# A change to a kernel

A Trainium2 kernel in Tile for eight cores. Each change is traced through the code before it is run; then its result is given, and at the end why.

## The inputs

From the reference program:

~~~python
kernel_name = 'mk_vit_tower_d2_tok_img512_r4_68f498'
~~~

The reference program's inputs, by name, type and shape, before any split over the cores:

~~~text
x: bfloat16 [64, 3, 64, 64]
L0_tok_W: bfloat16 [128, 768]
L0_tok_b: bfloat16 [128]
L0_attn_W_in: bfloat16 [512, 128]
L0_attn_b_in: bfloat16 [512]
L0_attn_W_out: bfloat16 [128, 256]
L0_attn_b_out: bfloat16 [128]
L0_ffn_Wg: bfloat16 [128, 8]
L0_ffn_W1: bfloat16 [8, 128, 128]
L0_ffn_b1: bfloat16 [8, 128]
L0_ffn_W2: bfloat16 [8, 128, 128]
L0_ffn_b2: bfloat16 [8, 128]
L0_ffn_gamma: bfloat16 [8, 128]
L0_ffn_beta: bfloat16 [8, 128]
L1_attn_Wq: bfloat16 [8, 128, 128]
L1_attn_bq: bfloat16 [8, 128]
L1_attn_Wk: bfloat16 [8, 128, 128]
L1_attn_bk: bfloat16 [8, 128]
L1_attn_Wv: bfloat16 [8, 128, 128]
L1_attn_bv: bfloat16 [8, 128]
L1_attn_Wo: bfloat16 [1024, 128]
L1_ffn_gate_w: bfloat16 [8, 128]
L1_ffn_biases: bfloat16 [8]
L1_ffn_w1: bfloat16 [8, 128, 256]
L1_ffn_w3: bfloat16 [8, 128, 256]
L1_ffn_w2: bfloat16 [8, 256, 128]
L1_ffn_sw1: bfloat16 [128, 256]
L1_ffn_sw3: bfloat16 [128, 256]
L1_ffn_sw2: bfloat16 [256, 128]
~~~

## The kernel

This version passes the check below. Lines that stand in the diff are not repeated here, as marked.

~~~python
import concourse.bass as bass
import concourse.tile as tile
from concourse import mybir
BF = mybir.dt.bfloat16
F32 = mybir.dt.float32
ALU = mybir.AluOpType
ACT = mybir.ActivationFunctionType
AX = mybir.AxisListType
PS = bass.MemoryType.PSUM
CORES = ("core_a", "core_b", "hbm")
def input_shard_spec():
    return {
        "x": (CORES, None, None, None),
        "L1_attn_Wq": (CORES, None, None),
        "L1_attn_bq": (CORES, None),
        "L1_attn_Wk": (CORES, None, None),
        "L1_attn_bk": (CORES, None),
        "L1_attn_Wv": (CORES, None, None),
        "L1_attn_bv": (CORES, None),
        "L1_attn_Wo": (CORES, None),
    }
def kernel(tc, ins, outs):
    nc = tc.nc
    ins = {k: v[tuple(slice(None) for _ in v.shape)] for k, v in ins.items()}
    outs = [v[tuple(slice(None) for _ in v.shape)] for v in outs]
    PE, DVE, SC, GP = nc.tensor, nc.vector, nc.scalar, nc.gpsimd
    from contextlib import ExitStack
    with ExitStack() as es:
        wp = es.enter_context(tc.tile_pool(name="wp", bufs=1))
        sp = es.enter_context(tc.tile_pool(name="sp", bufs=2))
        pres = es.enter_context(tc.tile_pool(name="pres", bufs=1, space=PS))
        ptp = es.enter_context(tc.tile_pool(name="ptp", bufs=2, space=PS))
# ... lines 33 to 54 stand in the diff
            nc.sync.dma_start(t[:], ins["L1_attn_" + n][0])
# ... lines 56 to 109 stand in the diff
        GP.affine_select(out=bmask[:], in_=bmask[:], compare_op=ALU.is_ge, fill=0.0, base=0,
# ... lines 111 to 216 stand in the diff
        allA = W([128, 8, 258], BF, "allA")
        with tc.collective(replica_groups=[list(range(8))], shared_outs=[allA[:]], sems=1) as cc:
# ... lines 219 to 328 stand in the diff
        DVE.tensor_sub(Sm[:], pS[:], m8[:].unsqueeze(2).broadcast_to([128, 8, 16]))
        Ex = sp.tile([128, 8, 16], F32, name="Ex")
        SC.activation(Ex[:], Sm[:], ACT.Exp)
        s8 = sp.tile([128, 8], F32, name="s8")
        DVE.reduce_sum(s8[:], Ex[:], AX.X)
        r8 = sp.tile([128, 8], F32, name="r8")
# ... lines 335 to 365 stand in the diff
        DVE.max(mx[:], lg[:, 0:8])
        mb = sp.tile([128, 8], F32, name="mb4")
# ... lines 368 to 426 stand in the diff
~~~

## The check

Each version is built for the chip and then run in the instruction-level simulator with its race detector on. The run must end, and the outputs must be finite and agree with the reference within bounds. A version can fail by a data race, a semaphore race, a deadlock, NaN or inf, wrong values, a read of memory that it has not written, or a refusal by the build. The simulator fills memory that was never written with NaN and refuses most reads of bytes that still belong to an earlier tile. Tile gives a tile its slot at its first write; tiles of one tag take their slots in the order in which the code first writes them, while other ready work may be reordered; a deadlock over slots is found when the kernel is built.

## Change 1, to the kernel above

~~~diff
--- before.py
+++ after.py
@@ -33,22 +33,29 @@
         pa = es.enter_context(tc.tile_pool(name="pa", bufs=5, space=PS))
         def W(shape, dt, name):
             return wp.tile(shape, dt, name=name)
+        MM = lambda out, lhsT, rhs, start=False, stop=False: PE.matmul(
+            out, lhsT, rhs, start=start, stop=stop, skip_group_check=True)
+        SC.preload_act_table_set("natural_log_exp_and_others")
         x96 = W([96, 1024], BF, "x96")
-        nc.sync.dma_start(x96[:], ins["x"].rearrange("b c (i p) w -> (b c i) (p w)", p=16))
+        xs = ins["x"].rearrange("b c (i p) w -> (b c i) (p w)", p=16)
+        for hh in range(2):
+            nc.sync.dma_start(x96[:, hh * 512:(hh + 1) * 512], xs[:, hh * 512:(hh + 1) * 512])
         tokW = W([128, 768], BF, "tokW")
         nc.scalar.dma_start(tokW[:], ins["L0_tok_W"])
         Win = W([128, 4, 128], BF, "Win")
         nc.sync.dma_start(Win[:], ins["L0_attn_W_in"].rearrange("(c p) d -> p c d", p=128))
         Wout = W([128, 256], BF, "Wout")
-        nc.scalar.dma_start(Wout[:], ins["L0_attn_W_out"])
+        nc.sync.dma_start(Wout[:], ins["L0_attn_W_out"])
         tokb = W([1, 128], BF, "tokb")
-        nc.sync.dma_start(tokb[:], ins["L0_tok_b"].unsqueeze(0))
+        nc.scalar.dma_start(tokb[:], ins["L0_tok_b"].unsqueeze(0))
         bin_ = W([1, 512], BF, "bin_")
-        nc.sync.dma_start(bin_[:], ins["L0_attn_b_in"].unsqueeze(0))
+        nc.scalar.dma_start(bin_[:], ins["L0_attn_b_in"].unsqueeze(0))
         bout = W([1, 128], BF, "bout")
-        nc.sync.dma_start(bout[:], ins["L0_attn_b_out"].unsqueeze(0))
+        nc.scalar.dma_start(bout[:], ins["L0_attn_b_out"].unsqueeze(0))
         Wg = W([128, 8], BF, "Wg")
-        nc.sync.dma_start(Wg[:], ins["L0_ffn_Wg"])
+        nc.scalar.dma_start(Wg[:], ins["L0_ffn_Wg"])
+        W1 = W([128, 8, 128], BF, "W1")
+        nc.sync.dma_start(W1[:], ins["L0_ffn_W1"].rearrange("e d h -> d e h"))
         qkv = {}
         for n in ("Wq", "Wk", "Wv"):
             t = W([128, 128], BF, n)
@@ -56,54 +63,48 @@
             qkv[n] = t
         Wo = W([128, 128], BF, "Wo")
         nc.sync.dma_start(Wo[:], ins["L1_attn_Wo"])
-        bqv = W([1, 256], BF, "bqv")
-        nc.sync.dma_start(bqv[:, 0:128], ins["L1_attn_bq"])
-        nc.sync.dma_start(bqv[:, 128:256], ins["L1_attn_bv"])
-        W1 = W([128, 8, 128], BF, "W1")
-        nc.sync.dma_start(W1[:], ins["L0_ffn_W1"].rearrange("e d h -> d e h"))
         W2 = W([128, 8, 128], BF, "W2")
         nc.sync.dma_start(W2[:], ins["L0_ffn_W2"].rearrange("e h d -> h e d"))
-        b1 = W([1, 1024], BF, "b1")
-        nc.sync.dma_start(b1[:], ins["L0_ffn_b1"].flatten().unsqueeze(0))
-        b2 = W([1, 1024], BF, "b2")
-        nc.sync.dma_start(b2[:], ins["L0_ffn_b2"].flatten().unsqueeze(0))
-        gam = W([1, 1024], BF, "gam")
-        nc.sync.dma_start(gam[:], ins["L0_ffn_gamma"].flatten().unsqueeze(0))
-        rows = W([24, 128], BF, "rows")
-        nc.sync.dma_start(rows[0:8, :], ins["L0_ffn_beta"])
-        nc.sync.dma_start(rows[8:16, :], ins["L0_ffn_gamma"])
-        gb8 = W([8, 128], BF, "gb8")
-        nc.sync.dma_start(gb8[:], ins["L0_ffn_gamma"])
-        bb8 = W([8, 128], BF, "bb8")
-        nc.sync.dma_start(bb8[:], ins["L0_ffn_b2"])
-        gw = W([8, 128], BF, "gw")
-        nc.sync.dma_start(gw[:], ins["L1_ffn_gate_w"])
-        gbias = W([1, 8], BF, "gbias")
-        nc.sync.dma_start(gbias[:], ins["L1_ffn_biases"].unsqueeze(0))
         w1 = W([128, 9, 256], BF, "w1")
         nc.sync.dma_start(w1[:, 8, :], ins["L1_ffn_sw1"])
         nc.sync.dma_start(w1[:, 0:8, :], ins["L1_ffn_w1"].rearrange("e d h -> d e h"))
         w3 = W([128, 9, 256], BF, "w3")
         nc.sync.dma_start(w3[:, 8, :], ins["L1_ffn_sw3"])
         nc.sync.dma_start(w3[:, 0:8, :], ins["L1_ffn_w3"].rearrange("e d h -> d e h"))
-        w2 = W([128, 18, 128], BF, "w2")
-        nc.sync.dma_start(w2[:, 16:18, :], ins["L1_ffn_sw2"].rearrange("(c h) d -> h c d", h=128))
-        nc.sync.dma_start(w2[:, 0:16, :], ins["L1_ffn_w2"].rearrange("e (c h) d -> h (e c) d", h=128))
+        w2 = W([128, 9, 2, 128], BF, "w2")
+        nc.sync.dma_start(w2[:, 8], ins["L1_ffn_sw2"].rearrange("(h c) d -> h c d", c=2))
+        nc.sync.dma_start(w2[:, 0:8], ins["L1_ffn_w2"].rearrange("e (h c) d -> h e c d", c=2))
         idf = W([128, 128], F32, "idf")
         GP.memset(idf[:], 0.0)
         GP.affine_select(out=idf[:], in_=idf[:], compare_op=ALU.not_equal, fill=1.0, base=0,
                          pattern=[[-1, 128]], channel_multiplier=1)
         idb = W([128, 128], BF, "idb")
-        GP.tensor_copy(idb[:], idf[:])
-        ones = W([1, 512], BF, "ones")
+        DVE.tensor_copy(idb[:], idf[:])
+        ones = W([1, 128], BF, "ones")
         DVE.memset(ones[:], 1.0)
-        mhalf = W([128, 8], F32, "mhalf")
-        DVE.memset(mhalf[:], -0.5)
-        sel = W([16, 8, 128], BF, "sel")
-        GP.memset(sel[:], 0.0)
-        GP.affine_select(out=sel[:], in_=sel[:], compare_op=ALU.not_equal, fill=1.0, base=0,
+        eps = W([128, 1], F32, "eps")
+        DVE.memset(eps[:], 1e-5)
+        bqv = W([1, 256], BF, "bqv")
+        GP.dma_start(bqv[:, 0:128], ins["L1_attn_bq"])
+        GP.dma_start(bqv[:, 128:256], ins["L1_attn_bv"])
+        selb = W([9, 8, 128], BF, "selb")
+        GP.memset(selb[:], 0.0)
+        GP.affine_select(out=selb[:], in_=selb[:], compare_op=ALU.not_equal, fill=-1e30, base=0,
                          pattern=[[-1, 8], [0, 128]], channel_multiplier=1)
-        GP.affine_select(out=sel[:], in_=sel[:], compare_op=ALU.not_equal, fill=1.0, base=-8,
+        GP.dma_start(selb[8:9], ins["L0_ffn_b1"].unsqueeze(0))
+        b2 = W([8, 128], BF, "b2")
+        GP.dma_start(b2[:], ins["L0_ffn_b2"])
+        gam = W([8, 128], BF, "gam")
+        GP.dma_start(gam[:], ins["L0_ffn_gamma"])
+        bet = W([8, 128], BF, "bet")
+        GP.dma_start(bet[:], ins["L0_ffn_beta"])
+        gw = W([8, 128], BF, "gw")
+        GP.dma_start(gw[:], ins["L1_ffn_gate_w"])
+        gbias = W([1, 8], BF, "gbias")
+        GP.dma_start(gbias[:], ins["L1_ffn_biases"].unsqueeze(0))
+        oh = W([8, 8, 128], BF, "oh")
+        GP.memset(oh[:], 0.0)
+        GP.affine_select(out=oh[:], in_=oh[:], compare_op=ALU.not_equal, fill=1.0, base=0,
                          pattern=[[-1, 8], [0, 128]], channel_multiplier=1)
         bmask = W([128, 8, 16], BF, "bmask")
         GP.memset(bmask[:], 1.0)
@@ -111,106 +112,113 @@
                          pattern=[[-16, 8], [0, 16]], channel_multiplier=1)
         GP.affine_select(out=bmask[:], in_=bmask[:], compare_op=ALU.is_ge, fill=0.0, base=15,
                          pattern=[[16, 8], [0, 16]], channel_multiplier=-1)
-        def transp(dst, src_list, dt=BF):
-            n = len(src_list)
-            pt = ptp.tile([128, n, 128], BF, name="pt", tag="tp")
-            for i, s in enumerate(src_list):
+        def transp(srcs):
+            pt = ptp.tile([128, len(srcs), 128], BF, name="pt", tag="tp")
+            for i, s in enumerate(srcs):
                 PE.transpose(pt[:, i, 0:s.shape[0]], s, idb[0:s.shape[0], 0:s.shape[0]])
             return pt
+        xr = W([96, 2, 4, 8, 16], BF, "xr")
+        xT = W([128, 2, 3, 128], BF, "xT")
         WT = W([128, 6, 128], BF, "WT")
-        pt = transp(None, [tokW[:, i * 128:(i + 1) * 128] for i in range(6)])
-        SC.copy(WT[:], pt[:])
-        xT = W([128, 6, 128], BF, "xT")
         xv = x96[:].rearrange("p (h y j z) -> p h j y z", h=2, y=8, j=4)
-        xr = W([96, 2, 4, 8, 16], BF, "xr")
         for hh in range(2):
-            for j in range(4):
-                (DVE, GP)[j % 2].tensor_copy(xr[:, hh, j], xv[:, hh, j])
+            DVE.tensor_copy(xr[:, hh], xv[:, hh])
+        res = pres.tile([128, 128], F32, name="res")
+        MM(res[:], ones[:], tokb[:], start=True)
         for hh in range(2):
             px = ptp.tile([128, 4, 96], BF, name="px", tag="tp")
             for j in range(4):
                 PE.transpose(px[:, j, :], xr[:, hh, j].rearrange("p y z -> p (y z)"), idb[0:96, 0:96])
-            src = px[:].rearrange("p j (b c i) -> p c b i j", b=8, c=3)
             for c in range(3):
-                d = xT[:, c * 2 + hh, :].rearrange("p (b i j) -> p b i j", b=8, i=4)
-                (DVE.tensor_copy if hh == 0 else SC.copy)(d, src[:, c])
-        res = pres.tile([128, 128], F32, name="res")
-        PE.matmul(res[:], ones[:, 0:128], tokb[:], start=True, stop=False, skip_group_check=True)
+                d = xT[:, hh, c].rearrange("p (b i j) -> p b i j", b=8, i=4)
+                DVE.tensor_copy(d, px[:].rearrange("p j (b c i) -> p c b i j", b=8, c=3)[:, c])
+        pt = transp([tokW[:, i * 128:(i + 1) * 128] for i in range(6)])
+        SC.copy(WT[:, 0:3], pt[:, 0:3])
+        SC.copy(WT[:, 3:6], pt[:, 3:6])
         for k in range(6):
-            PE.matmul(res[:], xT[:, k, :], WT[:, k, :], start=False, stop=(k == 5), skip_group_check=True)
+            MM(res[:], xT[:, k % 2, k // 2, :], WT[:, k, :], stop=(k == 5))
         WinT = W([128, 4, 128], BF, "WinT")
-        pt = transp(None, [Win[:, i, :] for i in range(4)])
-        SC.copy(WinT[:], pt[:])
-        WoutT = W([128, 2, 128], BF, "WoutT")
-        pt = transp(None, [Wout[:, i * 128:(i + 1) * 128] for i in range(2)])
+        pt = transp([Win[:, i, :] for i in range(4)])
+        SC.mul(WinT[:, 0:2], pt[:, 0:2], 2.0)
+        SC.copy(WinT[:, 2:4], pt[:, 2:4])
+        bin2 = W([1, 512], BF, "bin2")
+        DVE.tensor_scalar(bin2[:, 0:256], bin_[:, 0:256], 2.0, None, ALU.mult)
+        DVE.tensor_copy(bin2[:, 256:512], bin_[:, 256:512])
+        WoutT = W([128, 2, 128], F32, "WoutT")
+        pt = transp([Wout[:, i * 128:(i + 1) * 128] for i in range(2)])
         SC.mul(WoutT[:], pt[:], 0.25)
-        def layernorm(n, want_lo=True):
+        def rsqrt(out, var):
+            n = var.shape[1]
+            l = sp.tile([128, n], F32, name="lnv")
+            SC.activation(l[:], var, ACT.Ln, bias=eps[:])
+            SC.activation(out, l[:], ACT.Exp, scale=-0.5)
+        def layernorm(n, src, want_lo=True):
             st = sp.tile([128, 6], F32, name="st" + n)
-            DVE.bn_stats(st[:], res[:])
+            DVE.bn_stats(st[:], src)
             mv = sp.tile([128, 2], F32, name="mv" + n)
             DVE.bn_aggr(mv[:], st[:])
-            ve = sp.tile([128, 1], F32, name="ve" + n)
-            DVE.tensor_scalar_add(ve[:], mv[:, 1:2], 1e-5)
             rs = sp.tile([128, 1], F32, name="rs" + n)
-            GP.tensor_tensor(rs[:], ve[:], mhalf[:, 0:1], ALU.pow)
+            rsqrt(rs[:], mv[:, 1:2])
+            xc = sp.tile([128, 128], F32, name="xc" + n)
+            DVE.tensor_scalar(xc[:], src, mv[:, 0:1], None, ALU.subtract)
             xh = sp.tile([128, 128], F32, name="xh" + n)
-            DVE.tensor_scalar(xh[:], res[:], mv[:, 0:1], rs[:], ALU.subtract, ALU.mult)
+            DVE.tensor_scalar(xh[:], xc[:], rs[:], None, ALU.mult)
             pt = ptp.tile([128, 128], F32, name="ptx", tag="tp")
             PE.transpose(pt[:], xh[:], idf[:])
             hi = sp.tile([128, 128], BF, name="hi" + n)
-            SC.copy(hi[:], pt[:])
+            DVE.tensor_copy(hi[:], pt[:])
             lo = None
             if want_lo:
                 lo = sp.tile([128, 128], BF, name="lo" + n)
                 DVE.tensor_sub(lo[:], pt[:], hi[:])
             return hi, lo
-        hi, lo = layernorm("1")
+        pg = pa.tile([128, 256], F32, name="pg", tag="a")
         ph = pa.tile([128, 256], F32, name="ph", tag="a")
-        pg = pa.tile([128, 256], F32, name="pg", tag="a")
         for c in (2, 3, 0, 1):
             o = (ph if c < 2 else pg)[:, (c % 2) * 128:(c % 2 + 1) * 128]
-            PE.matmul(o, bin_[:, c * 128:(c + 1) * 128], ones[:, 0:128], start=True, stop=False, skip_group_check=True)
-            PE.matmul(o, WinT[:, c, :], hi[:], start=False, stop=False, skip_group_check=True)
-            PE.matmul(o, WinT[:, c, :], lo[:], start=False, stop=True, skip_group_check=True)
+            MM(o, bin2[:, c * 128:(c + 1) * 128], ones[:], start=(c % 2 == 0))
+        hi, lo = layernorm("1", res[:])
+        SC.preload_act_table_set("exp_and_others")
+        for cs in ((2, 3), (0, 1)):
+            for t in (hi, lo):
+                for c in cs:
+                    o = (ph if c < 2 else pg)[:, (c % 2) * 128:(c % 2 + 1) * 128]
+                    MM(o, WinT[:, c, :], t[:], stop=(t is lo))
+        MM(res[:], ones[:], bout[:])
         tg = sp.tile([128, 256], F32, name="tg")
         SC.activation(tg[:], pg[:], ACT.Tanh, scale=0.5)
         th = sp.tile([128, 256], F32, name="th")
-        SC.activation(th[:], ph[:], ACT.Tanh, scale=0.5)
+        SC.activation(th[:], ph[:], ACT.Tanh, scale=0.25)
+        SC.preload_act_table_set("natural_log_exp_and_others")
         r2 = sp.tile([128, 256], F32, name="r2")
-        DVE.tensor_scalar(r2[:], ph[:], 0.0, 2.0, ALU.max, ALU.mult)
+        DVE.tensor_scalar(r2[:], ph[:], 0.0, 1.0, ALU.max, ALU.add)
         ga = sp.tile([128, 256], F32, name="ga")
         DVE.tensor_scalar(ga[:], tg[:], -0.5, 0.5, ALU.mult, ALU.add)
-        DVE.memset(ga[:, 0:256:16], 0.0)
-        t1 = sp.tile([128, 256], F32, name="t1")
-        GP.tensor_scalar(t1[:], tg[:], 1.0, None, ALU.add)
+        GP.memset(ga[:, 0:256:16], 0.0)
         u = sp.tile([128, 256], F32, name="u")
-        DVE.scalar_tensor_tensor(u[:], th[:], 0.0, r2[:], ALU.min, ALU.add)
         gb = sp.tile([128, 256], F32, name="gb")
-        DVE.scalar_tensor_tensor(gb[:], u[:], 1.0, t1[:], ALU.add, ALU.mult)
-        H = sp.tile([128, 256], F32, name="H")
-        DVE.tensor_tensor_scan(H[:], ga[:], gb[:], 0.0, ALU.mult, ALU.add)
-        Hh = sp.tile([128, 256], BF, name="Hh")
-        DVE.tensor_copy(Hh[:], H[:])
-        Hl = sp.tile([128, 256], BF, name="Hl")
-        DVE.tensor_sub(Hl[:], H[:], Hh[:])
-        PE.matmul(res[:], ones[:, 0:128], bout[:], start=False, stop=False, skip_group_check=True)
-        for t in (Hh, Hl):
-            for c in range(2):
-                PE.matmul(res[:], t[:, c * 128:(c + 1) * 128], WoutT[:, c, :], start=False,
-                          stop=(t is Hl and c == 1), skip_group_check=True)
-        pt = transp(None, [qkv["Wq"][:], qkv["Wk"][:], qkv["Wv"][:]])
+        H = [sp.tile([128, 128], F32, name="H%d" % c) for c in range(2)]
+        sl = [slice(0, 128), slice(128, 256)]
+        for c in range(2):
+            DVE.scalar_tensor_tensor(u[:, sl[c]], th[:, sl[c]], 0.0, r2[:, sl[c]], ALU.min, ALU.add)
+        for c in range(2):
+            DVE.scalar_tensor_tensor(gb[:, sl[c]], tg[:, sl[c]], 1.0, u[:, sl[c]], ALU.add, ALU.mult)
+        for c in range(2):
+            DVE.tensor_tensor_scan(H[c][:], ga[:, sl[c]], gb[:, sl[c]], 0.0, ALU.mult, ALU.add)
+            MM(res[:], H[c][:], WoutT[:, c, :], stop=(c == 1))
+        pt = transp([qkv["Wq"][:], qkv["Wk"][:], qkv["Wv"][:]])
         qkvT = W([128, 3, 128], BF, "qkvT")
         SC.copy(qkvT[:], pt[:])
         pb = ptp.tile([128, 2, 2], BF, name="pb", tag="tp")
         PE.transpose(pb[:, 0, 0:1], bqv[:, 0:128], idb[0:1, 0:1])
         PE.transpose(pb[:, 1, 0:1], bqv[:, 128:256], idb[0:1, 0:1])
         bT = W([128, 2, 1], BF, "bT")
-        DVE.tensor_copy(bT[:], pb[:, :, 0:1])
+        SC.copy(bT[:], pb[:, :, 0:1])
         pAM = pa.tile([128, 258], F32, name="pAM", tag="a")
-        PE.matmul(pAM[:, 0:128], qkvT[:, 0, :], qkvT[:, 1, :], start=True, stop=True, skip_group_check=True)
-        PE.matmul(pAM[:, 128:129], qkvT[:, 1, :], bT[:, 0, :], start=True, stop=True, skip_group_check=True)
-        PE.matmul(pAM[:, 129:257], qkvT[:, 2, :], Wo[:], start=True, stop=True, skip_group_check=True)
-        PE.matmul(pAM[:, 257:258], Wo[:], bT[:, 1, :], start=True, stop=True, skip_group_check=True)
+        MM(pAM[:, 0:128], qkvT[:, 0, :], qkvT[:, 1, :], start=True)
+        MM(pAM[:, 128:129], qkvT[:, 1, :], bT[:, 0, :], start=True)
+        MM(pAM[:, 129:257], qkvT[:, 2, :], Wo[:], start=True)
+        MM(pAM[:, 257:258], Wo[:], bT[:, 1, :], start=True, stop=True)
         mineA = W([128, 258], BF, "mineA")
         SC.mul(mineA[:, 0:129], pAM[:, 0:129], 128.0 ** -0.5)
         SC.copy(mineA[:, 129:258], pAM[:, 129:258])
@@ -219,110 +227,112 @@
             (recv,) = cc.sems
             cc.remote_dma_broadcast_einops(allA[:], mineA[:], remote_sem=recv, repeat="R p f -> S p R f")
             cc.wait_inc(recv, 16, acquire=[allA[:]])
-        W2g = W([128, 8, 128], BF, "W2g")
-        for hf in range(2):
-            pgm = pa.tile([128, 512], F32, name="pgm", tag="a")
-            PE.matmul(pgm[:], ones[:, 0:128], gam[:, hf * 512:(hf + 1) * 512], start=True, stop=True)
-            DVE.tensor_mul(W2g[:, hf * 4:(hf + 1) * 4, :], W2[:, hf * 4:(hf + 1) * 4, :],
-                           pgm[:].rearrange("p (e d) -> p e d", e=4))
-        gb2 = W([8, 128], BF, "gb2")
-        GP.tensor_mul(gb2[:], gb8[:], bb8[:])
-        nc.sync.dma_start(rows[16:24, :], gb2[:])
-        hi, lo = layernorm("2")
+        hi, lo = layernorm("2", res[:])
+        ph4 = [pa.tile([128, 2, 2, 128], F32, name="ph4", tag="a") for _ in range(4)]
         pl = ptp.tile([128, 8], F32, name="pl", tag="tp")
-        PE.matmul(pl[:], hi[:], Wg[:], start=True, stop=False)
-        PE.matmul(pl[:], lo[:], Wg[:], start=False, stop=True)
-        hT = W([128, 8, 128], BF, "hT")
-        for hf in range(2):
-            pm = pa.tile([128, 512], F32, name="pm", tag="a")
-            for i in range(4):
-                e = hf * 4 + i
-                o = pm[:, i * 128:(i + 1) * 128]
-                PE.matmul(o, b1[:, e * 128:(e + 1) * 128], ones[:, 0:128], start=True, stop=False, skip_group_check=True)
-                PE.matmul(o, W1[:, e, :], hi[:], start=False, stop=True, skip_group_check=True)
-            d = hT[:, hf * 4:(hf + 1) * 4, :].rearrange("p e t -> p (e t)")
-            if hf == 0:
-                SC.activation(d, pm[:], ACT.Relu)
-            else:
-                DVE.tensor_scalar_max(d, pm[:], 0.0)
+        MM(pl[:], hi[:], Wg[:], start=True)
+        MM(pl[:], lo[:], Wg[:], stop=True)
+        hib = hi[:].unsqueeze(1).broadcast_to([128, 2, 128])
+        for e in range(8):
+            MM(ph4[e // 2][:, e % 2], W1[:, e, :], hib, start=(e % 2 == 0))
         lg = sp.tile([128, 8], F32, name="lg")
         DVE.tensor_copy(lg[:], pl[:])
         mx = sp.tile([128, 8], F32, name="mx")
         DVE.max(mx[:], lg[:])
-        df = sp.tile([128, 1], F32, name="df")
-        DVE.tensor_sub(df[:], mx[:, 0:1], mx[:, 1:2])
-        tt = sp.tile([128, 1], F32, name="tt")
-        SC.activation(tt[:], df[:], ACT.Tanh, scale=0.5)
-        g12 = sp.tile([128, 2], F32, name="g12")
-        DVE.tensor_scalar(g12[:, 0:1], tt[:], 0.5, 0.5, ALU.mult, ALU.add)
-        DVE.tensor_scalar(g12[:, 1:2], tt[:], -0.5, 0.5, ALU.mult, ALU.add)
-        c0 = sp.tile([128, 8], F32, name="c0")
-        DVE.tensor_scalar(c0[:], lg[:], mx[:, 0:1], g12[:, 0:1], ALU.is_equal, ALU.mult)
-        c1 = sp.tile([128, 8], F32, name="c1")
-        DVE.tensor_scalar(c1[:], lg[:], mx[:, 1:2], g12[:, 1:2], ALU.is_equal, ALU.mult)
-        cw = sp.tile([128, 8], F32, name="cw")
-        DVE.tensor_add(cw[:], c0[:], c1[:])
-        st8 = W([128, 8, 6], F32, "st8")
-        mv8 = W([128, 8, 2], F32, "mv8")
+        lgb = lg[:].unsqueeze(1).broadcast_to([128, 2, 8])
+        mxb = mx[:, 0:2].unsqueeze(2).broadcast_to([128, 2, 8])
+        ne = sp.tile([128, 2, 8], BF, name="ne")
+        DVE.tensor_tensor(ne[:], lgb, mxb, ALU.not_equal)
+        pn = ptp.tile([8, 2, 128], BF, name="pn", tag="tp")
+        for k in range(2):
+            PE.transpose(pn[:, k, :], ne[:, k, :], idb[:])
+        mT = W([9, 2, 128], BF, "mT")
+        GP.memset(mT[:], 1.0)
+        DVE.tensor_copy(mT[0:8], pn[:])
+        for e in range(8):
+            MM(ph4[e // 2][:, e % 2], selb[:, e, :], mT[:], stop=True)
+        dm = sp.tile([128, 1], F32, name="dm")
+        DVE.tensor_sub(dm[:], mx[:, 1:2], mx[:, 0:1])
+        ed = sp.tile([128, 1], F32, name="ed")
+        SC.activation(ed[:], dm[:], ACT.Exp)
+        e1 = sp.tile([128, 1], F32, name="e1")
+        GP.tensor_scalar(e1[:], ed[:], 1.0, None, ALU.add)
+        g = sp.tile([128, 2], F32, name="g")
+        DVE.reciprocal(g[:, 0:1], e1[:])
+        GP.tensor_tensor(g[:, 1:2], g[:, 0:1], ed[:], ALU.mult)
+        oT = sp.tile([8, 2, 128], BF, name="oT")
+        GP.tensor_scalar(oT[:], mT[0:8], -1.0, 1.0, ALU.mult, ALU.add)
+        hT = [W([128, 2, 2, 128], BF, "hT%d" % i) for i in range(4)]
+        for i in range(4):
+            if i % 2 == 0:
+                SC.activation(hT[i][:], ph4[i][:], ACT.Relu)
+            else:
+                DVE.tensor_scalar_max(hT[i][:], ph4[i][:], 0.0)
+        py = pa.tile([128, 2, 128], F32, name="py", tag="a")
+        for k in range(2):
+            MM(py[:, k, :], oT[:, k, :], b2[:], start=(k == 0))
+        for e in range(8):
+            for k in range(2):
+                MM(py[:, k, :], hT[e // 2][:, e % 2, k, :], W2[:, e, :], stop=(e == 7))
+        pG2 = ptp.tile([128, 2, 128], F32, name="pG2", tag="tp")
+        pB2 = ptp.tile([128, 2, 128], F32, name="pB2", tag="tp")
+        for k in range(2):
+            MM(pG2[:, k, :], oT[:, k, :], gam[:], start=(k == 0), stop=(k == 1))
+        for k in range(2):
+            MM(pB2[:, k, :], oT[:, k, :], bet[:], start=(k == 0), stop=(k == 1))
+        G2 = sp.tile([128, 2, 128], F32, name="G2")
+        SC.copy(G2[:], pG2[:])
+        rb = sp.tile([128, 128], F32, name="rb")
+        DVE.scalar_tensor_tensor(rb[:], pB2[:, 0, :], g[:, 0:1], res[:], ALU.mult, ALU.add)
+        rb2 = sp.tile([128, 128], F32, name="rb2")
+        DVE.scalar_tensor_tensor(rb2[:], pB2[:, 1, :], g[:, 1:2], rb[:], ALU.mult, ALU.add)
+        st2 = sp.tile([128, 2, 6], F32, name="st2k")
+        mv2 = sp.tile([128, 2, 2], F32, name="mv2k")
+        for k in range(2):
+            DVE.bn_stats(st2[:, k, :], py[:, k, :])
+        for k in range(2):
+            DVE.bn_aggr(mv2[:, k, :], st2[:, k, :])
+        rs2 = sp.tile([128, 2], F32, name="rs2k")
+        rsqrt(rs2[:], mv2[:, :, 1])
+        w = sp.tile([128, 2, 128], F32, name="wk")
+        for k in range(2):
+            DVE.scalar_tensor_tensor(w[:, k, :], py[:, k, :], mv2[:, k, 0:1], G2[:, k, :], ALU.subtract, ALU.mult)
+        a2 = sp.tile([128, 2], F32, name="a2")
+        DVE.tensor_mul(a2[:], g[:], rs2[:])
+        hA = sp.tile([128, 128], F32, name="hA")
+        DVE.scalar_tensor_tensor(hA[:], w[:, 0, :], a2[:, 0:1], rb2[:], ALU.mult, ALU.add)
+        h2 = sp.tile([128, 128], F32, name="h2")
+        DVE.scalar_tensor_tensor(h2[:], w[:, 1, :], a2[:, 1:2], hA[:], ALU.mult, ALU.add)
+        kbm = W([128, 16], BF, "kbm")
+        DVE.tensor_copy(kbm[:, 0:8], allA[:, :, 128])
+        pk = ptp.tile([8, 128], BF, name="pk", tag="tp")
+        PE.transpose(pk[:], kbm[:, 0:8], idb[:])
+        kbr = W([8, 128], BF, "kbr")
+        DVE.tensor_copy(kbr[:], pk[:])
+        mbs = sp.tile([128, 1], F32, name="mbs")
+        DVE.reduce_sum(mbs[:], allA[:, :, 257], AX.X)
+        mbd = sp.tile([128, 128], BF, name="mbd")
+        DVE.tensor_copy(mbd[:], mbs[:].broadcast_to([128, 128]))
+        hi, _ = layernorm("3", h2[:], want_lo=False)
+        MM(res[:], idf[:], h2[:], start=True)
+        MM(res[:], mbd[:], idb[:])
+        GT = W([128, 8, 8, 16], BF, "GT")
+        pG = [pa.tile([128, 4, 128], F32, name="pG", tag="a") for _ in range(2)]
         for hf in range(2):
-            py = pa.tile([128, 512], F32, name="py", tag="a")
+            MM(pG[hf][:], kbr[:], oh[:, hf * 4:(hf + 1) * 4, :], start=True)
+        for hf in range(2):
             for i in range(4):
-                e = hf * 4 + i
-                PE.matmul(py[:, i * 128:(i + 1) * 128], ones[:, 0:128], b2[:, e * 128:(e + 1) * 128], start=True, stop=False, skip_group_check=True)
-                PE.matmul(py[:, i * 128:(i + 1) * 128], hT[:, e, :], W2[:, e, :], start=False, stop=True, skip_group_check=True)
-            for i in range(4):
-                e = hf * 4 + i
-                DVE.bn_stats(st8[:, e, :], py[:, i * 128:(i + 1) * 128])
-                DVE.bn_aggr(mv8[:, e, :], st8[:, e, :])
-        ve8 = sp.tile([128, 8], F32, name="ve8")
-        DVE.tensor_scalar_add(ve8[:], mv8[:, :, 1], 1e-5)
-        rs8 = sp.tile([128, 8], F32, name="rs8")
-        GP.tensor_tensor(rs8[:], ve8[:], mhalf[:], ALU.pow)
-        a8 = sp.tile([128, 8], F32, name="a8")
-        DVE.tensor_mul(a8[:], cw[:], rs8[:])
-        cols = sp.tile([128, 64], BF, name="cols")
-        DVE.tensor_copy(cols[:, 0:8], a8[:])
-        DVE.tensor_sub(cols[:, 8:16], a8[:], cols[:, 0:8])
-        DVE.tensor_copy(cols[:, 32:40], cw[:])
-        DVE.scalar_tensor_tensor(cols[:, 40:48], mv8[:, :, 0], -1.0, a8[:], ALU.mult, ALU.mult)
-        DVE.tensor_copy(cols[:, 48:56], cols[:, 0:8])
-        pc = ptp.tile([64, 2, 128], BF, name="pc", tag="tp")
-        PE.transpose(pc[0:16, 0, :], cols[:, 0:16], idb[:])
-        PE.transpose(pc[0:24, 1, :], cols[:, 32:56], idb[:])
-        colT = sp.tile([64, 2, 128], BF, name="colT")
-        DVE.tensor_copy(colT[0:16, 0, :], pc[0:16, 0, :])
-        SC.copy(colT[0:24, 1, :], pc[0:24, 1, :])
-        PE.matmul(res[:], colT[0:24, 1, :], rows[:], start=False, stop=False, skip_group_check=True)
-        ah = W([128, 8, 128], BF, "ah")
-        for hf in range(2):
-            pbc = pa.tile([128, 512], F32, name="pbc", tag="a")
-            for i in range(4):
-                PE.matmul(pbc[:, i * 128:(i + 1) * 128], sel[:, hf * 4 + i, :], colT[0:16, 0, :], start=True, stop=True, skip_group_check=True)
-            DVE.tensor_mul(ah[:, hf * 4:(hf + 1) * 4, :], hT[:, hf * 4:(hf + 1) * 4, :],
-                           pbc[:].rearrange("p (e t) -> p e t", e=4))
-            for i in range(4):
-                e = hf * 4 + i
-                PE.matmul(res[:], ah[:, e, :], W2g[:, e, :], start=False, stop=(e == 7), skip_group_check=True)
-        kb = W([128, 8], F32, "kb")
-        DVE.tensor_copy(kb[:], allA[:, :, 128])
-        hi, _ = layernorm("3", want_lo=False)
-        GT = W([128, 8, 8, 16], BF, "GT")
-        for hf in range(2):
-            pG = pa.tile([128, 512], F32, name="pG", tag="a")
-            for i in range(4):
-                PE.matmul(pG[:, i * 128:(i + 1) * 128], allA[:, hf * 4 + i, 0:128], hi[:], start=True, stop=True, skip_group_check=True)
-            for i in range(4):
-                h = hf * 4 + i
-                DVE.tensor_scalar_add(GT[:, :, h, :], pG[:, i * 128:(i + 1) * 128].rearrange("p (b q) -> p b q", b=8),
-                                      kb[:, h:h + 1])
+                MM(pG[hf][:, i, :], allA[:, hf * 4 + i, 0:128], hi[:], stop=(i == 3))
+            d = GT[:, :, hf * 4:(hf + 1) * 4, :].rearrange("p b h q -> p h b q")
+            (SC.copy if hf == 0 else DVE.tensor_copy)(d, pG[hf][:].rearrange("p h (b q) -> p h b q", b=8))
+        pS = ptp.tile([128, 8, 16], F32, name="pS", tag="tp")
+        for b in range(8):
+            MM(pS[:, b, :], GT[:, b].rearrange("p h q -> p (h q)"), hi[:, b * 16:(b + 1) * 16], start=True, stop=True)
         Vm = W([128, 8, 128], BF, "Vm")
         for hf in range(2):
-            pV = pa.tile([128, 512], F32, name="pV", tag="a")
-            PE.matmul(pV[:], hi[:], allA[:, hf * 4:(hf + 1) * 4, 129:257], start=True, stop=True)
-            SC.copy(Vm[:, hf * 4:(hf + 1) * 4, :], pV[:].rearrange("p (h t) -> p h t", h=4))
-        pS = ptp.tile([128, 8, 16], F32, name="pS", tag="tp")
-        for b in range(8):
-            PE.matmul(pS[:, b, :], GT[:, b].rearrange("p h q -> p (h q)"), hi[:, b * 16:(b + 1) * 16], start=True, stop=True, skip_group_check=True)
+            pV = pa.tile([128, 4, 128], F32, name="pV", tag="a")
+            MM(pV[:], hi[:], allA[:, hf * 4:(hf + 1) * 4, 129:257], start=True, stop=True)
+            SC.copy(Vm[:, hf * 4:(hf + 1) * 4, :], pV[:])
         m8 = sp.tile([128, 8], F32, name="m8")
         DVE.reduce_max(m8[:], pS[:], AX.X)
         Sm = sp.tile([128, 8, 16], F32, name="Sm")
@@ -335,31 +345,26 @@
         DVE.reciprocal(r8[:], s8[:])
         P = sp.tile([128, 8, 16], BF, name="P")
         DVE.tensor_mul(P[:], Ex[:], r8[:].unsqueeze(2).broadcast_to([128, 8, 16]))
-        pT = ptp.tile([128, 128], BF, name="pT", tag="tp")
-        PE.transpose(pT[:], P[:].rearrange("p b k -> p (b k)"), idb[:])
-        PT = W([128, 8, 8, 16], BF, "PT")
-        Tb = sp.tile([128, 8, 16], BF, name="Tb")
-        DVE.tensor_copy(Tb[:].rearrange("p h q -> p (h q)"), pT[:])
+        pT = ptp.tile([128, 8, 16], BF, name="pT", tag="tp")
+        PE.transpose(pT[:].rearrange("p h q -> p (h q)"), P[:].rearrange("p b k -> p (b k)"), idb[:])
+        PT = [W([128, 4, 8, 16], BF, "PT%d" % i) for i in range(2)]
+        for i in range(2):
+            DVE.tensor_mul(PT[i][:], pT[:, 4 * i:4 * i + 4, :].unsqueeze(2).broadcast_to([128, 4, 8, 16]),
+                           bmask[:].unsqueeze(1).broadcast_to([128, 4, 8, 16]))
         for h in range(8):
-            DVE.tensor_mul(PT[:, h], Tb[:, h, :].unsqueeze(1).broadcast_to([128, 8, 16]), bmask[:])
-        mbs = sp.tile([128, 1], F32, name="mbs")
-        DVE.reduce_sum(mbs[:], allA[:, :, 257], AX.X)
-        mbd = sp.tile([128, 128], BF, name="mbd")
-        DVE.tensor_copy(mbd[:], mbs[:].broadcast_to([128, 128]))
-        PE.matmul(res[:], mbd[:], idb[:], start=False, stop=False, skip_group_check=True)
-        for h in range(8):
-            PE.matmul(res[:], PT[:, h].rearrange("p b q -> p (b q)"), Vm[:, h, :], start=False, stop=(h == 7), skip_group_check=True)
-        pt = ptp.tile([128, 8], BF, name="pgw", tag="tp")
-        PE.transpose(pt[:], gw[:], idb[0:8, 0:8])
+            MM(res[:], PT[h // 4][:, h % 4].rearrange("p b q -> p (b q)"), Vm[:, h, :], stop=(h == 7))
+        pgw = ptp.tile([128, 8], BF, name="pgw", tag="tp")
+        PE.transpose(pgw[:], gw[:], idb[0:8, 0:8])
         gwT = W([128, 8], BF, "gwT")
-        DVE.tensor_copy(gwT[:], pt[:])
-        hi, lo = layernorm("4")
+        DVE.tensor_copy(gwT[:], pgw[:])
+        hi, lo = layernorm("4", res[:])
+        SC.preload_act_table_set("silu_and_others")
         pl = ptp.tile([128, 16], F32, name="pl4", tag="tp")
-        PE.matmul(pl[:, 8:16], ones[:, 0:128], gbias[:], start=True, stop=False, skip_group_check=True)
-        PE.matmul(pl[:, 8:16], hi[:], gwT[:], start=False, stop=False, skip_group_check=True)
-        PE.matmul(pl[:, 8:16], lo[:], gwT[:], start=False, stop=True, skip_group_check=True)
-        PE.matmul(pl[:, 0:8], hi[:], gwT[:], start=True, stop=False, skip_group_check=True)
-        PE.matmul(pl[:, 0:8], lo[:], gwT[:], start=False, stop=True, skip_group_check=True)
+        MM(pl[:, 8:16], ones[:], gbias[:], start=True)
+        for t in (hi, lo):
+            MM(pl[:, 8:16], t[:], gwT[:], stop=(t is lo))
+        MM(pl[:, 0:8], hi[:], gwT[:], start=True)
+        MM(pl[:, 0:8], lo[:], gwT[:], stop=True)
         lg = sp.tile([128, 16], F32, name="lg4")
         DVE.tensor_copy(lg[:], pl[:])
         mx = sp.tile([128, 8], F32, name="mx4")
@@ -368,59 +373,57 @@
         DVE.max(mb[:], lg[:, 8:16])
         t2 = sp.tile([128, 2], F32, name="t2")
         SC.activation(t2[:], mx[:, 0:2], ACT.Tanh, scale=0.5)
-        p2 = sp.tile([128, 2], F32, name="p2")
-        DVE.tensor_scalar(p2[:], t2[:], 0.5, 0.5, ALU.mult, ALU.add)
         sm = sp.tile([128, 1], F32, name="sm")
-        DVE.reduce_sum(sm[:], p2[:], AX.X)
+        GP.tensor_scalar(sm[:], t2[:, 0:1], t2[:, 1:2], 2.0, ALU.add, ALU.add)
         rc = sp.tile([128, 1], F32, name="rc")
         DVE.reciprocal(rc[:], sm[:])
-        pn = sp.tile([128, 2], F32, name="pn")
-        DVE.tensor_scalar_mul(pn[:], p2[:], rc[:])
+        p2 = sp.tile([128, 2], F32, name="p2")
+        GP.tensor_scalar(p2[:], t2[:], 1.0, rc[:], ALU.add, ALU.mult)
         c0 = sp.tile([128, 8], F32, name="d0")
-        DVE.tensor_scalar(c0[:], lg[:, 8:16], mb[:, 0:1], pn[:, 0:1], ALU.is_equal, ALU.mult)
+        GP.tensor_scalar(c0[:], lg[:, 8:16], mb[:, 0:1], p2[:, 0:1], ALU.is_equal, ALU.mult)
         c1 = sp.tile([128, 8], F32, name="d1")
-        DVE.tensor_scalar(c1[:], lg[:, 8:16], mb[:, 1:2], pn[:, 1:2], ALU.is_equal, ALU.mult)
-        cw = sp.tile([128, 8], BF, name="dw")
-        DVE.tensor_add(cw[:], c0[:], c1[:])
-        pc = ptp.tile([8, 128], BF, name="pc4", tag="tp")
-        PE.transpose(pc[:], cw[:], idb[:])
-        cT = sp.tile([8, 128], BF, name="cT")
-        DVE.tensor_copy(cT[:], pc[:])
-        xc = W([128, 8, 128], BF, "xc")
-        for hf in range(2):
-            pbc = pa.tile([128, 512], F32, name="pbc4", tag="a")
-            for i in range(4):
-                PE.matmul(pbc[:, i * 128:(i + 1) * 128], sel[0:8, hf * 4 + i, :], cT[:], start=True, stop=True, skip_group_check=True)
-            DVE.tensor_mul(xc[:, hf * 4:(hf + 1) * 4, :], hi[:].unsqueeze(1).broadcast_to([128, 4, 128]),
-                           pbc[:].rearrange("p (e t) -> p e t", e=4))
-        for g in (4, 0, 1, 2, 3):
-            es_ = [8] if g == 4 else [2 * g, 2 * g + 1]
-            n = len(es_) * 256
-            pu = pa.tile([128, 512], F32, name="pu", tag="a")
-            pv = pa.tile([128, 512], F32, name="pv", tag="a")
-            for i, e in enumerate(es_):
-                for c in range(2):
-                    k = (i * 2 + c) * 128
-                    PE.matmul(pu[:, k:k + 128], w1[:, e, c * 128:(c + 1) * 128], hi[:], start=True, stop=True, skip_group_check=True)
-            for i, e in enumerate(es_):
-                for c in range(2):
-                    k = (i * 2 + c) * 128
-                    PE.matmul(pv[:, k:k + 128], w3[:, e, c * 128:(c + 1) * 128], hi[:] if e == 8 else xc[:, e, :],
-                              start=True, stop=True, skip_group_check=True)
-            su = sp.tile([128, 512], BF, name="su")
+        GP.tensor_scalar(c1[:], lg[:, 8:16], mb[:, 1:2], p2[:, 1:2], ALU.is_equal, ALU.mult)
+        cw = sp.tile([128, 8], F32, name="dw")
+        GP.tensor_tensor(cw[:], c0[:], c1[:], ALU.add)
+        dg = [W([128, 128], BF, "dg%d" % e) for e in range(8)]
+        for e in range(8):
+            GP.tensor_scalar(dg[e][:], idb[:], cw[:, e:e + 1], None, ALU.mult)
+        py4 = [None, None]
+        Y = [W([128, 4, 128], BF, "Y%d" % i) for i in range(2)]
+        for gq in (4, 0, 1, 2, 3):
+            es_ = [8] if gq == 4 else [2 * gq, 2 * gq + 1]
+            n = len(es_)
+            pu = pa.tile([128, 2, 2, 128], F32, name="pu", tag="a")
+            pv = pa.tile([128, 2, 2, 128], F32, name="pv", tag="a")
+            for wt, po in ((w1, pu), (w3, pv)):
+                for i, e in enumerate(es_):
+                    for c in range(2):
+                        MM(po[:, i, c, :], wt[:, e, c:256:2], hi[:], start=True, stop=True)
+            su = sp.tile([128, 2, 2, 128], BF, name="su")
             SC.activation(su[:, 0:n], pu[:, 0:n], ACT.Silu)
-            hh = sp.tile([128, 512], BF, name="hh")
+            hh = sp.tile([128, 2, 2, 128], BF, name="hh")
             DVE.tensor_mul(hh[:, 0:n], su[:, 0:n], pv[:, 0:n])
             for i, e in enumerate(es_):
-                for c in range(2):
-                    k = (i * 2 + c) * 128
-                    PE.matmul(res[:], hh[:, k:k + 128], w2[:, e * 2 + c, :], start=False,
-                              stop=(e == 7 and c == 1), skip_group_check=True)
+                if e == 8:
+                    for c in range(2):
+                        MM(res[:], hh[:, i, c, :], w2[:, e, c, :])
+                else:
+                    if e % 4 == 0:
+                        py4[e // 4] = ptp.tile([128, 4, 128], F32, name="py4", tag="tp")
+                    for c in range(2):
+                        MM(py4[e // 4][:, e % 4, :], hh[:, i, c, :], w2[:, e, c, :], start=(c == 0), stop=(c == 1))
+            if gq == 1:
+                SC.copy(Y[0][:], py4[0][:])
+            if gq == 3:
+                SC.copy(Y[1][:, 0:2], py4[1][:, 0:2])
+                DVE.tensor_copy(Y[1][:, 2:4], py4[1][:, 2:4])
+        for e in range(8):
+            MM(res[:], dg[e][:], Y[e // 4][:, e % 4, :], stop=(e == 7))
         fin = W([128, 128], BF, "fin")
-        DVE.tensor_copy(fin[:], res[:])
-        every = W([128, 8, 128], BF, "every")
+        SC.copy(fin[:], res[:])
+        every = W([64, 8, 2, 128], BF, "every")
         with tc.collective(replica_groups=[list(range(8))], shared_outs=[every[:]], sems=1) as cc:
             (recv,) = cc.sems
-            cc.remote_dma_broadcast_einops(every[:], fin[:], remote_sem=recv, repeat="R p f -> S p R f")
+            cc.remote_dma_broadcast_einops(every[:], fin[:], remote_sem=recv, repeat="R (q s) f -> S q R s f", sizes={"s": 2})
             cc.wait_inc(recv, 16, acquire=[every[:]])
-        nc.sync.dma_start(outs[0].rearrange("b n d -> (b n) d").rearrange("(r p) d -> p r d", p=128), every[:])
+        nc.sync.dma_start(outs[0].rearrange("b n d -> (b n) d").rearrange("(r p s) d -> p r s d", p=64, s=2), every[:])
~~~

### Trace

1. The hunks, in order.
 - Setup: an `MM` wrapper and a table preload. `x96` loads in halves, input loads move between queues, and `w2` becomes [128,9,2,128]. New tiles are `eps`, `selb`, `oh`, `gam`, `bet` and `b2`.
 - Layer 0: `xr`, `xT`, `WT`, doubled `WinT[:,0:2]` and `bin2`, fp32 `WoutT`, `rsqrt` through Ln and Exp, a split scan, `H[c]` in fp32.
 - MoE: `ph4` (tag "a"), `pn`, `mT`, `py`, `pG2`, `pB2` (tag "tp"), then `rb`, `rb2`, `h2`. `res` is restarted from `h2`.
 - Attention: `kbr`/`oh` bias into `pG`; `PT` in two parts.
 - Last layer: gate work on GP, diagonals `dg`, `py4` in "tp", `every` as [64,8,2,128].

2. Does the split load feed `xr` correctly? `xv` splits the columns as (h y j z) with h outermost, so half hh is columns hh*512 to hh*512+511, exactly one DMA. For k=0, 3 and 5, `xT[:, k % 2, k // 2, :]` gives (hh,c) = (0,0), (1,1), (1,2), which matches the old index c*2+hh. Closed.

3. Is the doubling consistent? Chunks 0 and 1 give `ph` = 2h. `tanh(0.25*2h)` is tanh(h/2), and `r2` = max(2h,0)+1. So `gb` = (tg+1)*(min(th,0)+2relu(h)+1), the old value. The scan split at column 128 is safe because `GP.memset(ga[:, 0:256:16], 0.0)` zeroes `ga` at 128.

4. Shared-bank groups: `start=(c % 2 == 0)` runs for c=2, and c=3 follows without it. The Trainium skill's PSUM page says that `first_mm` clears the bits of the whole bank on the quadrants written, so c=3 finds clear bits and overwrites. Both write the one bank of the tile `pg`, so they keep code order. The same holds for `ph4` (e even, then odd), `py`, `pG2` and `pB2`. In `py4`, each expert's c=0 start clears bits only after the previous expert's c=1, and data stays. Closed.

5. Tag "a", five slots. `pg`, `ph`, `pAM`, `ph4[0]` and `ph4[1]` take 1 to 5. `ph4[2]` and `ph4[3]` reuse 1 and 2 after the tanh, `r2` and `tg` reads. `py` reuses 3 after `mineA`, and `pG` reuses 4 and 5 after the relus. No release depends on a later tile. PSUM holds 1+2+5 = 8 banks, and each `ph4` is 2048 bytes.
 Tag "tp", two slots: `pl` is freed by `lg`, `pn` by `mT`, `pG2` by `G2`, `pB2` by `rb2`; then come `pk`, `ptx`, `pS`, `pT`, `pgw`, `ptx`, `pl4`, `py4`, `py4`. Each slot is freed by a reader that needs no later tile. No cycle.

6. Expert masking. `ne` is 1 where expert e is not rank k's choice, and `mT` is its transpose with row 8 left at 1 by `GP.memset(mT[:], 1.0)`. `selb` row p holds -1e30 at e=p, and row 8 receives b1 by DMA after the memset. So `ph4` gains b1 - 1e30*mT, and relu yields 0 for unchosen experts. Their W2 products are finite zeros, and `oT` = 1-mT picks b2, gamma and beta. Correct, with no inf.

7. Now the normalised combine:
`DVE.scalar_tensor_tensor(rb[:], pB2[:, 0, :], g[:, 0:1], res[:], ALU.mult, ALU.add)`.
`pB2` comes from `ptp` and `res` from `pres`, both opened with `space=PS`. Is this legal with two tensor inputs in PSUM? The Trainium skill's PSUM page says a VectorE instruction may take at most one tensor input from PSUM; given two, trn2 reads the second as zeros and reports no error. The pointer scalar `g` does not count, and the named exceptions do not include this instruction. So `rb` would become pB2*g0 + 0, and the residual held in `res` is lost.

8. Does anything restore the residual? `rb2` adds to `rb`, `hA` and `h2` build on `rb2`, and `MM(res[:], idf[:], h2[:], start=True)` overwrites the old `res`. Nothing re-adds it, so the stream after layer 0 lacks the whole skip path: finite and far off. The neighbouring `w` line has only `py` in PSUM, since `SC.copy(G2[:], pG2[:])` moved the other operand to SBUF. `rb2`, `lo` and `PT` also have one PSUM tensor each. This line is the only one with two.

9. Remaining attention: `kbm[:, 0:8]` is written before it is read. `kbr` against `oh` places head h's bias in `pG[:, h, :]`, then the `allA` products add. `PT[i]` covers heads 4i to 4i+3. Closed.

10. Last layer: `wt[:, e, c:256:2]` gives hidden index 2j+c on partition j, and `w2` is loaded as `(h c)`, so they match. The gate is (t+1)/(t0+t1+2), the old normalisation. `dg[e]` scales rows of `Y`, correctly per token.

11. Final gather: `R (q s) f -> S q R s f` puts source row 2q+s at `every[q, R, s]`, and the output view `(r p s)` reads row r*128+2p+s. Could the source step partitions in a later dim, which the skill's DMA page says mis-addresses? The (q s) dims have steps of two rows and one row, so they merge into one dim of 128 partitions; the helper's descriptors are not printed. The arithmetic itself agrees.

12. Weighing: slots, bits, masks and layouts close. The certain departure on every schedule is `rb`'s second PSUM tensor. The documented effect is zeros without an error, hence wrong finite values. A build refusal of that operand pair is the next possibility, and a simulator that simply reads both inputs would let the version pass. The forecast is wrong values, held with moderate confidence.

Verdict before the run: it gives wrong values (chance of passing: 42 in 100).

### Result

The version was refused by the build.

~~~text
AssertionError: scalar_tensor_tensor: in0 and in1 cannot both be in PSUM; an instruction reads at most one non-scalar input from PSUM (copy one to SBUF first)
~~~

## Trying a fix

Step 7 found this fault: the in0 and in1 of the message are `pB2[:, 0, :]` and `res[:]`, both PSUM, in the `rb` line. A repair can put one in SBUF; copying `res` leaves the `rb2` operands as they are. No other printed line pairs two.

~~~diff
--- before.py
+++ after.py
@@ -284,5 +284,7 @@
         SC.copy(G2[:], pG2[:])
         rb = sp.tile([128, 128], F32, name="rb")
-        DVE.scalar_tensor_tensor(rb[:], pB2[:, 0, :], g[:, 0:1], res[:], ALU.mult, ALU.add)
+        ressb = sp.tile([128, 128], F32, name="ressb")
+        SC.copy(ressb[:], res[:])
+        DVE.scalar_tensor_tensor(rb[:], pB2[:, 0, :], g[:, 0:1], ressb[:], ALU.mult, ALU.add)
         rb2 = sp.tile([128, 128], F32, name="rb2")
         DVE.scalar_tensor_tensor(rb2[:], pB2[:, 1, :], g[:, 1:2], rb[:], ALU.mult, ALU.add)
~~~

The `rb` line now reads one PSUM tensor, and `ressb` carries the residual in fp32 unchanged. The copy adds 512 bytes per partition in each of two SBUF slots and no PSUM slot; its read of `res` precedes the restart from `h2`. The refusal stopped the build at layer 0, so later lines are untested: the `(q s)` broadcast, the mixed groups in `pl4` and the Pool forms could still fail. These leave moderate to good odds. Chance of passing: 73 in 100.

The patched version passed the check.

The pass confirms that the `rb` operand pair was the only thing this check held against the change; no run tested another hunk alone, and the patched version was not run on a chip. The patch cures the fault: `rb` reads `pB2` from PSUM and the residual from `ressb`. It gives up one direct read of `res`, adding an SBUF tile and a Scalar copy that `rb` waits for. Copying `pB2` instead was another place to mend.

## Why change 1 failed

The deciding rule, in the message and on the Trainium skill's PSUM page, is that a VectorE instruction reads at most one tensor input from PSUM; a pointer scalar such as `g` does not count. Before the change no line added an expert bias to `res` on VectorE. TensorE did it, with `PE.matmul(res[:], colT[0:24, 1, :], rows[:], ...)`, which accumulates into PSUM from SBUF operands.

On a chip. The build refuses this version, so no program exists and nothing reaches a chip.

The trace in hindsight. Step 7 found the right line and the right rule. Its last sentence and steps 8 and 12 went wrong in following it only to "reads the second as zeros and reports no error", which describes hardware given such an instruction, and so to a lost residual and wrong values. That presumed the instruction would be built. Step 12 ranked a build refusal second without weighing that operand legality is static: both memory spaces are fixed by `pres` and `ptp` in the printed code, and the check lists build refusal as its own outcome. "Reports no error" on silicon does not mean no builder check. The forecast should have been a refusal by the build.

The other counts hold: PSUM pools of 1+2+5 = 8 banks, and `ph4` at 2\*2\*128\*4 = 2048 bytes. Step 8's statement that this line is the only one with two PSUM tensors agrees with the printed code. Step 1 has slips that decide nothing: it lists `mT` and `py` under tag "tp", though `mT` is a `wp` tile and `py` has tag "a", as step 5 uses it, and it calls `gam` and `b2` new, though they are old tiles with a new shape. The trace named no second fault. The `(q s)` source of step 11 stands unchanged in the patched version, and that version passed.

To carry over. When a change adds a VectorE instruction with two tensor inputs, or moves an input of one into PSUM, trace each to its pool and count the PSUM ones. Two break the rule; for `scalar_tensor_tensor` the message shows that the build refuses them, so forecast a build refusal, not the silent hardware result.
